# A change to a kernel

A Trainium2 kernel in raw Bass. Each change is traced through the code before it is run; then its result is given, and at the end why.

## The inputs

The reference program's inputs, by name, type and shape:

~~~text
L0_attn_y: float32 [8, 1024, 256]
L0_attn_Wq: float32 [1024, 256]
L0_attn_bq: float32 [1024]
L0_attn_Wk: float32 [1024, 256]
L0_attn_bk: float32 [1024]
L0_attn_Wv: float32 [1024, 256]
L0_attn_bv: float32 [1024]
L0_attn_Wo: float32 [256, 1024]
L0_attn_bo: float32 [256]
L0_ffn_router_w: float32 [64, 256]
L0_ffn_w_gate: float32 [64, 256, 192]
L0_ffn_w_up: float32 [64, 256, 192]
L0_ffn_w_down: float32 [64, 192, 256]
L0_ffn_ws_gate_up: float32 [256, 384]
L0_ffn_ws_down: float32 [192, 256]
~~~

## The kernel

This version passes the check below. Parts that the changes do not touch are left out, as marked.

~~~python
from contextlib import ExitStack
import concourse.bass as bass
from concourse import mybir
F32 = mybir.dt.float32
F32R = mybir.dt.float32r
BF16 = mybir.dt.bfloat16
U32 = mybir.dt.uint32
ALU = mybir.AluOpType
ACT = mybir.ActivationFunctionType
AX = mybir.AxisListType.X
P = 128
B, N, D = 8, 1024, 256
# ... lines 13 to 21 left out
KT = N // P
# ... lines 23 to 39 left out
def norm_stage(nc, ctx, io, keep):
# ... lines 41 to 139 left out
    def _(sp):
# ... lines 141 to 223 left out
        load_weights_of(sp, io, keep, 0, 0)
        load_weights_of(sp, io, keep, 1, 1)
# ... lines 226 to 257 left out
        def unit(i, par, more, weights=None):
# ... lines 259 to 331 left out
        def unit(i, par, more, weights=None):
# ... lines 333 to 615 left out
GROUP = KT // 2
# ... lines 617 to 636 left out
def run_steps(engine, step):
    for s, flags in HEAD:
        step(s, s % 2, flags)
# ... lines 640 to 642 left out
    for s, flags in TAIL:
        step(s, s % 2, flags)
def items(s, g):
    return (FIRST_ITEMS if is_step(s, 0) else ITEMS)[g]
def present(name, g, flags):
    return flags[HAS_ITEM[name]]
def is_step(s, n):
    return isinstance(s, int) and s == n
# ... lines 651 to 682 left out
def load_weights_of(sp, io, keep, p, par):
    hp = p % PAIRS
    sp.dma_start(f32(keep["w_qk"][:, par]), one(io["wqk"], hp, "p w a k c", "(o p) w a k c")
                 ).then_inc(keep["w_loaded"], DMA)
    sp.dma_start(keep["bias"][:, par, :], one(io["bqk"], hp, "p w", "(o p) w")).then_inc(keep["w_loaded"], DMA)
def attention_stage(nc, ctx, io, keep):
# ... lines 689 to 709 left out
    x_t, w_qk, bias = keep["x_t"], keep["w_qk"], keep["bias"]
# ... lines 711 to 769 left out
    x_loaded, w_loaded = keep["x_loaded"], keep["w_loaded"]
    v_loaded = sem("v_loaded")
    pj_filled = sem("pj_filled")
# ... lines 773 to 776 left out
    full_ready = sem("full_ready")
# ... lines 778 to 824 left out
    def _(pe):
# ... lines 826 to 829 left out
        def score(s, par, fin, g, i, h):
            half, kt, j = g // 2, GROUP * (g % 2) + i, 8 * g + 2 * i + h
# ... lines 832 to 836 left out
            if j == 0:
                if known(s, 1):
                    pe.wait_ge(ones_row, 1)
                if is_step(s, 0):
# ... lines 841 to 843 left out
            if is_step(s, 0) and j == 2 * SCORES // 4:
# ... lines 845 to 852 left out
        def quad(s, par, flags, q):
            g = q // 2
            fin, att, nxt, prj = flags
            if q == 0:
                pe.wait_ge(highs_ready, 4 * (s + 2))
            if q % 2 == 0:
                if prj:
                    pe.wait_ge(lows_ready, 4 * (s + 2) + g + 1)
                if att and 8 * g + 4 in WORK_TILES:
                    pe.wait_ge(probs_ready, SCORES * s + 8 * g + 5)
                if att and g == 0 and not is_step(s, 0):
                    pe.wait_ge(xt_copied, s + 1)
                if att and g == 1:
                    pe.wait_ge(gate_ready, s + 1)
                if att and g == 3:
                    pe.wait_ge(y_weighted, s + 1)
            if not known(QUADS * (s + 1) + 2 * q, 1):
                pe.wait_ge(quad_reduced, QUADS * (s + 1) + 2 * q)
            for part in range(2):
                for h in range(2):
                    rows = slice(DK * h, DK * (h + 1))
                    last = nc.tensor.matmul(work[:, 2 * h + part, :], high[rows, 1 - par, 0, q * P:(q + 1) * P],
                                            high[rows, 1 - par, 1, part * HALF:(part + 1) * HALF], start=True, stop=True)
                    if part == 1:
                        last.then_inc(quad_filled, 1)
        def pv(p, par, gg):
# ... lines 879 to 883 left out
            for i in range(GROUP):
                kt = GROUP * (gg % 2) + i
# ... lines 886 to 890 left out
        def add_up(s, par, fin):
            ring_free(s, SUM_PLACE, fin)
            if is_step(s, NP):
# ... lines 894 to 903 left out
        def item(s, par, flags, g, name):
            fin, att, nxt, prj = flags
            reduced = QUADS * (s + 1) + 4 * g
            if name == "PJ":
# ... lines 908 to 915 left out
                if nxt and not known(reduced - 1, 1):
# ... lines 917 to 939 left out
        def product(out, par, which, half):
            cols = slice(half * HALF, (half + 1) * HALF)
            terms = [(HIGH, HIGH), (LOW, HIGH), (HIGH, LOW)]
            for j, (wp, xp) in enumerate(terms):
                for kd in range(KD):
                    last = nc.tensor.matmul(out, w_qk[:, par, which, wp, kd, :], x_t[:, xp, kd, cols],
                                            start=(j == 0 and kd == 0), stop=(j == 2 and kd == KD - 1))
            last.then_inc(pj_filled, 1)
        def head():
            def first_rows(n):
                if n >= 3:
                    pe.wait_ge(rows_out, n - 2)
                for g in range(4):
                    j = 4 * n + g
                    last = nc.tensor.matmul(psum[:, 1 + n % 3, g * P:(g + 1) * P], flat[:, j * P:(j + 1) * P], upto[:],
                                            start=True, stop=True)
                last.then_inc(row_filled, 1)
            def table(lo, hi):
                pe.wait_ge(earlier_ready, 1)
                pe.wait_ge(full_ready, 4)
                for e in range(lo, hi):
                    for n, part in enumerate(halves):
                        last = nc.tensor.matmul(psum[:, n, 2 * e:2 * e + 2], earlier[part, e, :], has[part, :, e],
                                                start=True, stop=True)
                last.then_inc(table_filled, 1)
            def first_quad(q):
                for h in range(2):
                    if q:
                        pe.wait_ge(quad_reduced, 2 * (q - 1) + h + 1)
                    for part in range(2):
                        head_rows = slice(DK * h, DK * (h + 1))
                        last = nc.tensor.matmul(work[:, 2 * h + part, :], high[head_rows, 0, 0, q * P:(q + 1) * P],
                                                high[head_rows, 0, 1, part * HALF:(part + 1) * HALF],
                                                start=True, stop=True)
                    last.then_inc(quad_filled, 1)
            def second_project(g):
                if g >= 2:
                    pe.wait_ge(full_ready, 4 + g - 1)
                product(psum[:, SECOND[g], :], 1, g % 2, g // 2)
            flat = masks[:].rearrange("p j e -> p (j e)")
            pe.wait_ge(x_loaded[0], DMA)
            pe.wait_ge(x_loaded[1], DMA)
            pe.wait_ge(w_loaded, 2 * 2 * DMA)
            for g in FIRST:
                if g == 2:
                    pe.wait_ge(running_ready, 4)
                product(psum[:, g, :], 0, g % 2, g // 2)
            pe.wait_ge(highs_ready, 3)
            first_quad(0)
            pe.wait_ge(full_ready, 4)
            for n in range(3):
                first_rows(n)
            first_quad(1)
            for n in range(3, 6):
                first_rows(n)
            first_quad(2)
            for n in range(6, 8):
                first_rows(n)
            pe.wait_ge(rows_out, 7)
            table(0, E // 4)
            first_quad(3)
            table(E // 4, E // 2)
            pe.wait_ge(set_up, 4)
            pe.wait_ge(rows_out, 8)
            second_project(0)
            pe.wait_ge(highs_ready, 4)
            first_quad(4)
            second_project(1)
            first_quad(5)
            second_project(2)
            first_quad(6)
            second_project(3)
            first_quad(7)
            pe.wait_ge(table_ready, 1)
            pe.wait_ge(full_ready, 8)
        def step(s, par, flags):
            fin, att, nxt, prj = flags
            for g in range(SLOTS):
                for n in range(2 * GROUP):
                    if att:
# ... lines 1020 to 1026 stand in the diff
                if g == 0 and fin:
                    pv(s - 1, 1 - par, SLOTS - 1)
                if is_step(s, NP) and g == 0:
                    add_up(s, par, fin)
                if g > 0 and att:
                    pv(s, par, g - 1)
                if nxt:
                    quad(s, par, flags, 2 * g + 1)
        def tokens(u, par, k):
            out = psum[:, banks[par][k // 2], (k % 2) * D:(k % 2 + 1) * D]
            n = 0
            for batch in range(2):
                for w, o in ((HIGH, HIGH), (LOW, HIGH), (HIGH, LOW)):
                    if k == 0:
                        if o == HIGH and w == HIGH:
                            pe.wait_ge(ot_high, 2 * u + batch + 1)
                        elif o == LOW:
                            pe.wait_ge(ot_low, 2 * u + batch + 1)
                    for h in range(BATCH):
                        last = nc.tensor.matmul(out, ot(par, o, batch)[:, h, k * P:(k + 1) * P],
                                                wo[:, w, batch * BATCH + h, :],
                                                start=(n == 0), stop=(n == 3 * PAIRS - 1))
                        n += 1
            if k % 2:
                last.then_inc(y_filled, 1)
        def output():
            def unit(u, par):
                if not known(u, 2):
                    pe.wait_ge(y_ready, 2 * (u - 1))
                for k in range(UNIT):
                    tokens(u, par, k)
            pe.wait_ge(quad_reduced, QUADS * NP)
            pe.wait_ge(wo_high, PIECES)
            pe.wait_ge(wo_low, 1)
            unit(0, 0)
            pe.wait_ge(probs_ready, SCORES * NP)
            unit(1, 1)
            with pe.Fori(1, UNITS // 2) as i:
                unit(i * 2, 0)
                unit(i * 2 + 1, 1)
        head()
        run_steps(pe, step)
        output()
    @block.scalar
    def _(act):
        def item(s, par, g, name):
            if name == "PJ":
                which, half = g % 2, g // 2
                if g == 0 and is_step(s, 0):
                    for n in range(2):
                        act.wait_ge(first_placed[n], DMA * HALF_PLACED[n])
                elif g == 0:
                    act.wait_ge(placed, DMA * SHUFFLES * s)
                act.wait_ge(pj_filled, 4 * (s + 2) + g + 1)
                nc.scalar.activation(high[:, par, which, half * HALF:(half + 1) * HALF], work[:, 0, :],
                                     ACT.Identity, bias=bias[:, par, which:which + 1]).then_inc(highs_ready, 1)
            elif name == "XT":
                act.wait_ge(xt_filled, s + 1)
                nc.scalar.copy(x_et[:].rearrange("p k c -> p (k c)"), work[:, 1, 0:D]).then_inc(xt_copied, 1)
            elif name == "GU":
                act.wait_ge(gu_filled, s + 1)
                if not known(s, 1):
                    act.wait_ge(hidden_ready, s)
                nc.scalar.activation(silu[:], work[:, 1, P:3 * P], ACT.Exp, scale=-1.0)
                nc.scalar.copy(up_gate[:], work[:, 1, 0:3 * P])
                nc.scalar.copy(up_rest[:], work[F2:P, 1, 2 * P:3 * P]).then_inc(gate_ready, 1)
            elif name == "DN":
                act.wait_ge(dn_filled, s + 1)
                if not known(s, 2):
                    act.wait_ge(scattered, DMA * (s - 1))
                nc.scalar.activation(y_e[:, par, :], work[:, 1, 0:D], ACT.Copy, scale=x_e[:, par, bass.ds(s + D, 1)]
                                     ).then_inc(y_weighted, 1)
        def head():
            act.wait_ge(has_ones, 1)
            for n, part in enumerate(halves):
                mine = slice(n * E // 2, (n + 1) * E // 2)
                nc.scalar.copy(running[part, :], psum[halves[0], 2, mine]).then_inc(running_ready, 1)
                nc.scalar.copy(has[part, 1, :], psum[halves[1], 2, mine]).then_inc(running_ready, 1)
            def first_high(s, n, g, bank):
                which, half = g % 2, g // 2
                act.wait_ge(pj_filled, 4 * (s + 2) + n + 1)
# ... lines 1108 to 1111 left out
                nc.scalar.activation(full(n), bank, ACT.Identity, bias=bias[:, s % 2, which:which + 1]
                                     ).then_inc(full_ready, 1)
# ... lines 1114 to 1122 left out
        def exp(s, g, i, h):
            kt, j = GROUP * (g % 2) + i, 8 * g + 2 * i + h
            act.wait_ge(scores_ready, SCORES * s + j + 1)
            if h == 0:
# ... lines 1127 to 1129 left out
                if is_step(s, LAST) and g >= 2 and kt > LAST_FIRST:
# ... lines 1131 to 1169 left out
        def step(s, par, flags):
            fin, att, nxt, prj = flags
            for g in range(SLOTS):
                for n in range(2 * GROUP):
                    if att:
                        exp(s, g, n // 2, n % 2)
                    if n in items(s, g) and present(items(s, g)[n], g, flags):
                        item(s, par, g, items(s, g)[n])
                    if is_step(s, LAST - 1) and g >= 2 and n % 4 == 3:
                        split_weights(2 * (g - 2) + n // 4)
                    if is_step(s, LAST) and g >= 2 and n % 2:
# ... lines 1181 to 1183 left out
            if is_step(s, NP):
# ... lines 1185 to 1189 left out
    def _(dve):
# ... lines 1191 to 1195 left out
        def reduce(s, q):
            for h in range(2):
                dve.wait_ge(quad_filled, QUADS * (s + 1) + 2 * q + h + 1)
                col = GROUP * h + q % GROUP
                nc.vector.tensor_reduce(out=merged[:, q // GROUP, col:col + 1],
                                        in_=work[:, 2 * h:2 * h + 2, :].rearrange("p b c -> p (b c)"),
                                        axis=AX, op=ALU.max, negate=True).then_inc(quad_reduced, 1)
        def low_part(s, par, g):
# ... lines 1204 to 1206 left out
            if is_step(s, 0) and g == 0:
# ... lines 1208 to 1212 left out
        def shift(p, half):
            dve.wait_ge(quad_reduced, QUADS * p + 2 * GROUP * (half + 1))
# ... lines 1215 to 1217 left out
        def filler(s, par, flags, name):
            fin, att, nxt, prj = flags
# ... lines 1220 to 1254 left out
            elif name.startswith("TOKEN") and nxt:
# ... lines 1256 to 1271 left out
        def step(s, par, flags):
            fin, att, nxt, prj = flags
            for g in range(SLOTS):
                if g == 0 and att:
                    reduce(s - 1, 2 * SLOTS - 1)
                if g > 0 and nxt:
# ... lines 1278 to 1280 left out
                if g == 2 and nxt:
                    shift(s + 1, 0)
                for name in FILLERS[g][0] if not (is_step(s, LAST) and g == 2) else ("SILU0", "SILU1", "SILU2", "NORM0"):
                    filler(s, par, flags, name)
                if prj:
                    low_part(s, par, g)
                for name in FILLERS[g][1] if not (is_step(s, LAST) and g == 2) else ():
                    filler(s, par, flags, name)
                if is_step(s, LAST) and g == 2:
                    add_first()
                if nxt:
                    reduce(s, 2 * g)
                for name in FILLERS[g][2]:
                    filler(s, par, flags, name)
                if is_step(s, LAST) and g == 2:
                    dve.wait_ge(wo_high, PIECES)
                    nc.vector.tensor_tensor(wo[:, LOW], wo32[:], f32(wo[:, HIGH]), ALU.subtract).then_inc(wo_low, 1)
                if is_step(s, LAST) and g == 3:
# ... lines 1299 to 1301 left out
                if is_step(s, NP) and g == 1:
# ... lines 1303 to 1371 left out
        def head():
            nxt = (False, False, True, True)
# ... lines 1374 to 1378 left out
            for q in range(GROUP):
# ... lines 1380 to 1382 left out
            for q in range(GROUP, 2 * GROUP - 1):
                reduce(-1, q)
            for n in range(3):
                filler(-1, 1, nxt, f"TOKEN{n}")
# ... lines 1387 to 1390 left out
    def _(pool):
# ... lines 1392 to 1401 left out
        def low_of(s, n):
# ... lines 1403 to 1405 left out
            pool.wait_ge(full_ready, 4 * (s + 2) + n + 1)
# ... lines 1407 to 1419 left out
        def step(s, par, flags):
            fin, att, nxt, prj = flags
            if nxt:
                pool.wait_ge(tokens_ready, s + 1)
                gather_counts(s)
            for half in range(2) if att else ():
                for kt in range(1, KT):
                    if (half, kt) == ((0, LAST_FIRST + 1) if is_step(s, LAST) else (1, GROUP - 1)):
# ... lines 1428 to 1433 left out
                    if is_step(s, LAST) and kt > (LAST_SECOND if half else LAST_FIRST):
# ... lines 1435 to 1441 left out
                    else:
                        first = total
                        first_adds = LAST_FIRST if is_step(s, LAST) else KT - 1
# ... lines 1445 to 1448 left out
                if half == 0 and nxt:
                    fetch(s, par)
            if nxt and not att:
# ... lines 1452 to 1468 left out
            def unit(u, par):
                pool.wait_ge(xm_loaded, 2 * DMA * (u + 1))
                if not known(u, 2):
                    pool.wait_ge(y_ready, 2 * (u - 1))
                nc.gpsimd.tensor_tensor(rest[:, par], x_out[:, par], moe_sb[:, par], ALU.add).then_inc(rest_ready, 1)
            unit(0, 0)
            unit(1, 1)
            with pool.Fori(1, UNITS // 2) as i:
                unit(i * 2, 0)
                unit(i * 2 + 1, 1)
        run_steps(pool, step)
        pool.wait_ge(scattered, DMA * NP)
        output()
    @block.sync
    def _(sp):
        def shift_out(p, par, half):
            if known(p, 1):
                sp.wait_ge(shift_ready[half], p + 1)
            else:
                alone(sp, (standing, 1), (shift_placed[half], DMA * TURNS * p), (shift_ready[half], p + 1))
            for b in range(TURNS):
                to = q_rest[DK:DK + 1, par, half, :, :].rearrange("o h (q b i) -> o (h q) b i", b=TURNS, i=BLOCK)[:, :, b, :]
                sp.dma_start(f32(to), f32(turned[BLOCK * b:BLOCK * b + 2 * GROUP, half, :])
                             ).then_inc(shift_placed[half], DMA)
        def spread_out(p):
            waits = [(recip_ready, 4 * (p + 1))]
            if not known(p, 1):
                waits += [(spread, DMA * SPREAD * p), (out_normed, 2 * p)]
            alone(sp, (standing, 1), *waits)
            for h in range(2):
                for half in range(2):
                    group = slice((2 * h + half) * DK // 2, (2 * h + half + 1) * DK // 2)
                    for copy in range(2):
                        to = slice((2 * h + copy) * DK // 2, (2 * h + copy + 1) * DK // 2)
                        sp.dma_start(sum_all[to, half, :], recip[group, :]).then_inc(spread, DMA)
        def store(p, half):
            if known(p, 1):
                sp.wait_ge(out_normed, 2 * p + half + 1)
            else:
                alone(sp, (standing, 1), (out_stored[half], DMA * p), (out_normed, 2 * p + half + 1))
            sp.dma_start(one(io["ot"][:, :, half * HALF:(half + 1) * HALF], p, "p c", "(o p) c"), out_raw[:, half, :]
                         ).then_inc(out_stored[half], DMA)
        def place_keys(pp, done):
            for h in range(2):
                for to in (slice(0, DK), slice(DK, P)):
                    sp.dma_start(f32(k_full[to, pp, h, :]), f32(high[DK * h:DK * (h + 1), pp, 1, :])
                                 ).then_inc(done, DMA)
        def place_first(half):
            cols = slice(half * HALF, (half + 1) * HALF)
            for h in range(2):
                head_rows = slice(DK * h, DK * (h + 1))
                if half == 0:
                    sp.dma_start(f32(k_rest[0:DK, 0, h, :]), f32(low[head_rows, 0, 1, :])).then_inc(first_placed[0], DMA)
                for dst, to, src in ((q_full[:, 0, h, cols], slice(0, DK), high), (q_full[:, 0, h, cols], slice(DK, P), low),
                                     (q_rest[:, 0, half, h, :], slice(0, DK), high)):
                    sp.dma_start(f32(dst[to]), f32(src[head_rows, 0, 0, cols])).then_inc(first_placed[half], DMA)
        def place(pp):
            place_keys(pp, placed)
            for h in range(2):
                head_rows = slice(DK * h, DK * (h + 1))
                top, bottom = slice(0, DK), slice(DK, P)
                for dst, to, src, which in ((q_full, top, high, 0), (q_full, bottom, low, 0),
                                            (k_rest, top, low, 1)):
                    sp.dma_start(f32(dst[to, pp, h, :]), f32(src[head_rows, pp, which, :])).then_inc(placed, DMA)
                sp.dma_start(f32(q_rest[0:DK, pp, :, h, :]),
                             f32(high[head_rows, pp, 0, :]).rearrange("p (n c) -> p n c", c=HALF)).then_inc(placed, DMA)
        def load_expert(p, pp):
            sp.dma_start(w_gu[:, pp], one(io["w_gu"], p, "(k p) f", "p (o k) f")).then_inc(experts_loaded, DMA)
            sp.dma_start(w_d0[:, pp, :], io["w_down"][bass.ds(p, 1), 0:P, :].rearrange("o p d -> (o p) d")
                         ).then_inc(experts_loaded, DMA)
            if known(p, 1):
                sp.wait_ge(set_up, 4)
            sp.dma_start(w_d1[0:F2, pp, :], io["w_down"][bass.ds(p, 1), P:F, :].rearrange("o p d -> (o p) d")
                         ).then_inc(experts_loaded, DMA)
        def load_values(p, pp):
            sp.dma_start(v_sb[:, pp], one(io["v"], p, "p t c", "(o p) t c")).then_inc(v_loaded, DMA)
        def head():
            load_values(0, 0)
            load_expert(0, 0)
            sp.wait_ge(keep["v_stored"], DMA * UNIT * UNITS)
# ... lines 1549 to 1554 stand in the diff
                             rows[:, 8 * n:8 * n + 8, :]).then_inc(rows_stored, DMA)
            sp.wait_ge(lows_ready, 4)
# ... lines 1557 to 1564 stand in the diff
            p, pp = s + 1, 1 - par
            if is_step(s, LAST - 1):
                sp.wait_ge(lows_ready, 4 * NP)
                sp.dma_start(wo32[:], io["wo"].rearrange("(h p) d -> p h d", p=P)).then_inc(loaded_w, DMA)
                sp.dma_start(bv[:], io["bv"]).then_inc(loaded_b, DMA)
                sp.dma_start(const[:], io["bo"].to_broadcast([P, D])).then_inc(loaded_b, DMA)
            if nxt:
                waits = [(lows_ready, 4 * (s + 2))]
                if not known(s, 1):
                    waits.append((placed, DMA * SHUFFLES * s))
                if not known(s, 1):
                    waits.append((probs_ready, SCORES * s))
                alone(sp, (standing, 1), *waits)
                place(pp)
            if att:
                shift_out(s, par, 1)
            if is_step(s, LAST):
                for half in range(2):
                    sp.wait_ge(out_stored[half], DMA * PAIRS)
                sp.wait_ge(placed, DMA * SHUFFLES * LAST)
                sp.wait_ge(quad_filled, QUADS * NP)
                load_output(0, 0, 0)
            if nxt:
                waits = []
                if not known(s, 0):
                    waits.append((experts_loaded, 3 * DMA * (s + 1)))
                if not known(s, 1):
                    waits.append((y_weighted, s))
                alone(sp, (standing, 1), *waits)
                load_expert(p, pp)
            if nxt:
                waits = []
                if not known(s, 0):
                    waits.append((v_loaded, DMA * (s + 1)))
                if not known(s, 1):
                    waits.append((pv_done, 4 * s))
                alone(sp, (standing, 1), *waits)
                load_values(p, pp)
            if is_step(s, NP):
                for n in range(2):
                    sp.wait_ge(ot_loaded[n], 2 * DMA)
                sp.wait_ge(ot_low, 2)
                load_output(1, 0, 0)
            if is_step(s, NP):
                sp.wait_ge(pv_done, 4 * NP)
                sp.wait_ge(last_first, KT - 1 - LAST_FIRST)
                sp.wait_ge(last_sums, KT - 1 - LAST_SECOND)
                sp.wait_ge(scattered, DMA * NP)
                load_rest(0, 0)
            if fin:
                spread_out(s - 1)
            if is_step(s, LAST):
                for n in range(2):
                    sp.wait_ge(ot_loaded[n], DMA)
                load_output(0, 1, 1)
            if is_step(s, NP):
                sp.wait_ge(xm_loaded, 2 * DMA)
                load_rest(1, 1)
                for n in range(2):
                    sp.wait_ge(ot_loaded[n], 3 * DMA)
                sp.wait_ge(ot_low, 4)
                load_output(1, 1, 1)
                sp.wait_ge(xm_loaded, 2 * 2 * DMA)
                sp.wait_ge(rest_ready, 1)
                load_rest(2, 0)
            if loads:
                alone(sp, (standing, 1), (w_loaded, 2 * DMA * (s + 3)), (lows_ready, 4 * (s + 2) + 2),
                      (x_loaded[0], DMA * x_loads(s + 2)))
                load_weights_of(sp, io, keep, s + 3, pp)
                load_tokens(sp, io, keep, s + 3, 0)
            if fin:
                store(s - 1, 0)
            if nxt:
                shift_out(s + 1, pp, 0)
            if fin:
                store(s - 1, 1)
            if loads:
                alone(sp, (standing, 1), (lows_ready, 4 * (s + 2) + 4), (x_loaded[1], DMA * x_loads(s + 2)))
                load_tokens(sp, io, keep, s + 3, 1)
        def load_output(b, half, par):
# ... lines 1645 to 1691 left out
def build(nc, io):
# ... lines 1693 to 1701 left out
    with ExitStack() as ctx:
        keep = {
            "psum": ctx.enter_context(nc.psum_tensor("psum", [P, 8, HALF], F32)),
            "ident": ctx.enter_context(nc.sbuf_tensor("ident", [P, P], F32)),
        }
        for name in ("rank", "valid", "first"):
            keep[name] = ctx.enter_context(nc.sbuf_tensor(name, [P, E], F32))
        keep["x_t"] = ctx.enter_context(nc.sbuf_tensor("x_t", [P, 2, KD, N], F32R))
        with ExitStack() as over:
            keep["wo32"] = over.enter_context(nc.sbuf_tensor("wo32", [P, PAIRS, D], F32))
        keep["w_qk"] = ctx.enter_context(nc.sbuf_tensor("w_qk", [P, 2, 2, 2, KD, P], F32R))
        keep["bias"] = ctx.enter_context(nc.sbuf_tensor("bias", [P, 2, 2], F32))
        keep["loaded_w"] = ctx.enter_context(nc.semaphore("loaded_w"))
        keep["x_loaded"] = tuple(ctx.enter_context(nc.semaphore(f"xt_loaded{n}")) for n in range(2))
        for name in ("v_stored", "shared_stored"):
            keep[name] = ctx.enter_context(nc.semaphore(name))
        keep["w_loaded"] = ctx.enter_context(nc.semaphore("w_loaded"))
        keep["count_row"] = ctx.enter_context(nc.sbuf_tensor("count_row", [P, E], U32))
        with ExitStack() as mctx:
            def table(name, shape, dt=F32):
                keep[name] = mctx.enter_context(nc.sbuf_tensor(name, shape, dt))
# ... lines 1723 to 1740 left out
def kernel(**inputs):
# ... lines 1742 to 1757 left out
    io, feed = {}, {}
    for name, v in arrays.items():
        v = np.ascontiguousarray(v)
        feed[f"in_{name}"] = v
        io[name] = nc.dram_tensor(f"in_{name}", v.shape, F32, kind="ExternalInput").ap()
    io["out"] = nc.dram_tensor("out_y", (T, D), F32, kind="ExternalOutput").ap()
# ... lines 1764 to 1766 left out
~~~

## The check

Each version is built for the chip and then run in the instruction-level simulator with its race detector on. The run must end, and the outputs must be finite and agree with the reference within bounds. A version can fail by a data race, a semaphore race, a deadlock, NaN or inf, wrong values, a read of memory that it has not written, or a refusal by the build. The simulator fills memory that was never written with NaN and refuses most reads of bytes that still belong to an earlier tile.

## Change 1, to the kernel above

~~~diff
--- before.py
+++ after.py
@@ -1020,7 +1020,9 @@
                         score(s, par, fin, g, n // 2, n % 2)
                     if n in items(s, g) and present(items(s, g)[n], g, flags):
                         item(s, par, flags, g, items(s, g)[n])
-                if nxt:
+                    if is_step(s, 0) and g == 0 and n == GROUP + 1:
+                        quad(s, par, flags, 0)
+                if nxt and not (is_step(s, 0) and g == 0):
                     quad(s, par, flags, 2 * g)
                 if g == 0 and fin and not is_step(s, NP):
                     add_up(s, par, fin)
@@ -1549,6 +1551,8 @@
             sp.wait_ge(keep["shared_stored"], DMA * UNITS)
             sp.wait_ge(highs_ready, 2)
             place_keys(0, first_placed[0])
+            sp.wait_ge(pj_filled, 4)
+            load_weights_of(sp, io, keep, 2, 0)
             for n in range(4):
                 sp.wait_ge(rows_out, 2 * n + 2)
                 sp.dma_start(io["counts"].rearrange("(g r) q -> r g q", r=P)[:, 8 * n:8 * n + 8, :],
@@ -1557,8 +1561,6 @@
             place_first(0)
             shift_out(0, 0, 0)
             place_first(1)
-            sp.wait_ge(pj_filled, 4)
-            load_weights_of(sp, io, keep, 2, 0)
         def step(s, par, flags):
             fin, att, nxt, prj = flags
             loads = prj and not (isinstance(s, int) and s == NP - 3)
~~~

### Trace

1. Diff inventory.
   - Hunk 1, PE `step`: at s=0, g=0, `quad(s, par, flags, 0)` moves from after the n loop to after n == GROUP+1 = 5. It touches `work[:, 0..3]`, `high`, and `quad_filled`, with waits on `highs_ready`, `lows_ready` and `quad_reduced`, and on `probs_ready` only if tile 4 is in `WORK_TILES`.
   - Hunk 2, SP `head`: `wait_ge(pj_filled, 4)` and `load_weights_of(sp, io, keep, 2, 0)` are added after `place_keys(0, first_placed[0])`. They write `w_qk[:, 0]` and `bias[:, 0, :]` and increment `w_loaded`.
   - Hunk 3, SP `head`: the same two lines are removed from after `place_first(1)`.

2. Hunk 1, values. GROUP = 8//2 = 4, so n = 5. For s=0, q=0 the waits are `highs_ready` 8, `lows_ready` 4*2+0+1 = 9 if prj, `probs_ready` 5 if tile 4 is in `WORK_TILES`, and `quad_reduced` QUADS. The scores with j = 0..5 are already issued, so tile 4 is ahead of the wait for its exp. The wait for 5 can be met.

3. Can `lows_ready` 9 be met? `low_part(0, par, 0)` on DVE belongs to the PJ product of g=0, whose ACT copy waits `pj_filled` 9. PE must therefore issue PJ at n ≤ 5. `FIRST_ITEMS` is left out, so the place of PJ is not visible. If PJ sat at 6 or 7, PE would hang. Nothing printed shows that it does.

4. Can scores or items at n = 6, 7 touch `work` before `reduce(0, 0)`? The other WORK_TILES and the ring's wait lines are left out, and an item waits only on values up to `reduced` = QUADS. This stays open; no fault can be derived from printed lines. The hoisted condition drops no quad: g=0 runs it once, and slots g=1..3 keep the old call. nxt is presumably true at step 0, but the flags in HEAD are unprinted.

5. Hunk 2, the weights buffer. Readers of `w_qk[:, 0]` in the PE head are the four `product(psum[:, g, :], 0, ...)` calls over `FIRST`. Each ends with `last.then_inc(pj_filled, 1)`. The Trainium skill's TensorE page says matmuls complete in program order, so `pj_filled` ≥ 4 covers all four products. The overwrite of `w_qk[:, 0]` is ordered. `second_project` reads par 1 and is untouched.

6. Hunk 2, the semaphore. PE passes `wait_ge(w_loaded, 2 * 2 * DMA)` before any product, so the new increments follow that wait through `pj_filled`. The later `w_loaded` 2*DMA*(s+3) at s=0 expects three loads in total; the total is unchanged.

7. Hunk 2, the bias buffer. `load_weights_of` also issues `sp.dma_start(keep["bias"][:, par, :], ...)` with par = 0. Who still reads `bias[:, 0]`? ACT's `first_high(s, n, g, bank)` waits `pj_filled, 4 * (s + 2) + n + 1` and runs `nc.scalar.activation(full(n), bank, ACT.Identity, bias=bias[:, s % 2, which:which + 1]).then_inc(full_ready, 1)`. For the first pair s = -2: s % 2 = 0, and the waits are 1, 2, 3, 4 for n = 0..3. The n=3 activation starts only after `pj_filled` reaches 4, the very value that releases SP.

8. What did the old position supply? Before `place_first(0)` stands `sp.wait_ge(lows_ready, 4)`. Pool's `low_of` waits `full_ready, 4 * (s + 2) + n + 1`, so four lows imply `full_ready` 4, and hence all four `full(n)` reads of `bias[:, 0]` by ACT finished. The old load was behind that.

9. Does anything at the new position replace it? Ahead of it are `set_up` 4 (in `load_expert`), `v_stored`, `shared_stored`, `highs_ready` 2 and `pj_filled` 4. `highs_ready` 2 orders at most the early ACT work. `place_keys` is four DMA starts with no wait, and the `w_qk` DMA before the bias DMA orders nothing. PE never waits for `full_ready` 4 before its fourth `pj_filled` increment; within `FIRST` it waits only `running_ready` 4. `load_weights_of` has no wait of its own. So the bias write and the ACT reads for n=3 (and the `full` read for n=2) have no chain between them.

10. Does this need the left-out lines 1108 to 1111? The `full(n)` activation is printed with its bias operand, and `full_ready` counts it. Those omitted lines come before it and cannot signal its completion to SP. Columns also overlap: the DMA writes both `which` columns of par 0.

11. Weighing. The bias write against ACT's last `first_high` reads is unordered on every schedule and arises in the head, before step 0 of PE runs. The possible hang or bank conflict from the moved quad is later and rests on unseen tables. The forecast is that the race detector reports a data race on `bias`, even if DMA latency makes the values come out right.

Verdict before the run: it fails with a data race (chance of passing: 4 in 100).

### Result

The version failed with a data race.

~~~text
RaceCondition: Single-core race (core 0)
WRITE(bias) without proper synchronization with prior op READ(bias) which is Activation instruction #350, but this WRITE is only synchronized with Activation instructions through #349. The current op is SDMA packets on HWDGE queue of SP (qSPDynamicHW) engines 0,1,2,3,4,5,6,7,8,9,10,11,12,13,14,15 (#225 on engine 0).
Prior Instruction I-5792 : ACT Activation out=[dt.float32@sums0_set+512:[[2048, 128], [1, 512]]] in=[dt.float32@psum_set+1536:[[4096, 128], [1, 512]], dt.float32@bias_set+1:[[4, 128], [1, 1]], 1, 0] func=ActivationFunctionType.Identity  update:S[full_ready]++1
Current Instruction I-8761 :  SP DMACopy out=[dt.float32@bias_set:[[4, 128], [1, 2]]] in=[dt.float32@in_bqk_set+512:[[2, 128], [1, 2]]] queue=qSPDynamicHW mode=Copy oob_is_err=True cce_op=AluOpType.bypass single_packet=False ant_dge_precooked=True  update:S[w_loaded]+=16
~~~

## Trying a fix

Steps 7 to 9 found this: I-8761's `bias` write is unordered against I-5792, Activation #350, whose bank at psum offset 1536 fits g=3. Since every `full(n)` activation counts in `full_ready`, SP must see 4 before this load. Moving it back would undo the change.

~~~diff
--- before.py
+++ after.py
@@ -1553,4 +1553,5 @@
             place_keys(0, first_placed[0])
             sp.wait_ge(pj_filled, 4)
+            sp.wait_ge(full_ready, 4)
             load_weights_of(sp, io, keep, 2, 0)
             for n in range(4):
~~~

Count 4 orders all four `full(n)` reads before the bias write; the next increments follow the counted ones on ACT. PE needs the same count before `first_rows`, so SP should not deadlock ahead of the row stores. A left-out activation reading `bias[:, 0]` after the fourth is unlikely. The main risk is the moved `quad`: left-out item and tile tables may put other writes to `work` behind it, or hold `lows_ready` 9 back. Passing is likelier than not. Chance of passing: 82 in 100.

The patched version passed the check.

The pass confirms that the wait for `full_ready` 4 orders the bias write after all the counted reads; the patched version was not run on a chip. The patch cures the fault and keeps both moves. It gives up the overlap of this load with ACT's last `full(n)` activations. The row stores also stand behind the wait, but they likely needed that count already, since they wait for `rows_out` and PE waits for `full_ready` 4 before `first_rows`. The forecast's remark on a left-out activation was a guess, and no run tested the moved `quad` alone.

## Why change 1 failed

A DMA overwrite needs the completion of each compute engine's last read of the buffer, not that of the reader's producer; the rule comes from the message and the code. In the passing kernel `sp.wait_ge(lows_ready, 4)` stood before the load and likely covered all four `full(n)` reads through Pool's `low_of`. On a chip nothing orders the two in the failing version either, so a late activation could use pair 2's bias. That is not run.

The trace in hindsight. The forecast before the run was right, and steps 7 to 9 decided it. Step 9 is too narrow in "the ACT reads for n=3 (and the `full` read for n=2)", and so is step 11 in "ACT's last `first_high` reads". The message's output, `sums0_set+512`, is likely `full(1)`, so the unordered reads likely begin at n=1. Bank 3 with n=1 means that `FIRST` is likely not in the order 0 to 3.

Step 8 rested partly on the left-out lines of `low_of`; the pass with `full_ready` 4 fits it. Steps 3 and 4 left the moved `quad` open, over unprinted `FIRST_ITEMS` and ring waits. The patched version keeps that move and met neither a hang nor a race there in the simulator.

To carry over. When a load into a reused buffer is moved earlier, list every tensor that the helper writes and check that a wait covers the completion of each one's last reader. Here `pj_filled` covered PE's reads of `w_qk` but not ACT's reads of `bias`.
